# A change to a kernel

A Trainium2 kernel in raw Bass. Each change is traced through the code before it is run; then its result is given, and at the end why.

## The inputs

From the reference program:

~~~python
kernel_name = 'mk_decoder_postln_d1_seqx_r8_c48b53'
~~~

The reference program's inputs, by name, type and shape:

~~~text
x: float32 [64, 64, 256]
ctx_2048: float32 [64, 64, 256]
itok_BxS_0_1023: int32 [64, 64]
L0_attn_Wq: float32 [256, 2048]
L0_attn_Wk: float32 [256, 2048]
L0_attn_Wv: float32 [256, 2048]
L0_attn_Wproj: float32 [2048, 256]
L0_attn_q_rms_w: float32 [128]
L0_attn_k_rms_w: float32 [128]
L0_attn_subln_w: float32 [128]
L0_xattn_W_kvc: float32 [256, 64]
L0_xattn_W_dq: float32 [256, 96]
L0_xattn_W_uq: float32 [96, 2048]
L0_xattn_W_qr: float32 [96, 1024]
L0_xattn_W_uk: float32 [64, 2048]
L0_xattn_W_kr: float32 [64, 64]
L0_xattn_W_uv: float32 [64, 2048]
L0_xattn_W_o: float32 [2048, 256]
L0_ffn_w_gate: float32 [1024, 256]
L0_ffn_w_up: float32 [1024, 256]
L0_ffn_w_down: float32 [256, 1024]
~~~

## The kernel

This version passes the check below. Parts that the changes do not touch are left out, as marked.

~~~python
import concourse.bass as bass
from concourse import mybir
from concourse.alu_op_type import AluOpType as ALU
from contextlib import ExitStack
F32 = mybir.dt.float32
BF16 = mybir.dt.bfloat16
I32 = mybir.dt.int32
ACT = mybir.ActivationFunctionType
AX = mybir.AxisListType.X
P = 128
B, T, C = 64, 64, 256
TOK = B * T
H, D = 16, 128
CC = C // P
TILE = 512
NT = TOK // TILE
PB = TILE // P
NB = TOK // P
BT = TILE // T
KVC, QC, R = 64, 96, 64
HP = H // 2
DFF = 1024
FC = DFF // P
EPS = 1e-5
NEG = -1e30
EXP_LN = "natural_log_exp_and_others"
LOOKBACK = 8
MAGIC = 12582912.0
PASSES = ((0, 0), (0, 1), (1, 0))
def wait(eng, sem, count):
    if not isinstance(count, int) or count > 0:
        eng.wait_ge(sem, count)
def high(tile, rows, lo, hi):
    return tile[rows, lo:hi].bitcast(BF16)[:, 1::2]
def slots(eng, slot, heads, inner=NT, lags=4):
    last = heads * inner
    for j in range(inner):
        slot(0, j, j, lambda lag: lag <= j)
    with eng.Fori(1, heads) as h:
        for j in range(inner):
            slot(h, j, h * inner + j, lambda lag: True)
    for j in range(lags - 1):
        slot(heads, j, last + j, lambda lag: lag > j)
def at(tile, i):
    return tile[:, i] if isinstance(i, int) else tile[:, bass.ds(i, 1)].squeeze(1)
def build(nc, a, out):
    ctx = ExitStack()
    with ctx:
        def sem(name):
            return ctx.enter_context(nc.semaphore(name))
        def sb(name, shape, dt, where=ctx):
            return where.enter_context(nc.sbuf_tensor(name, shape, dt))
        X = sb("X", [P, NB, C], F32)
        ident = sb("ident", [P, P], F32)
        eps_col = sb("eps_col", [P, 1], F32)
        with ExitStack() as part:
            self_attention(nc, a, X, ident, eps_col, sem, lambda n, s, d: sb(n, s, d, part), part)
        with ExitStack() as part:
            layer_norm(nc, X, eps_col, sem, lambda n, s, d: sb(n, s, d, part), "ln1")
        with ExitStack() as part:
            cross_attention(nc, a, X, ident, sem, lambda n, s, d: sb(n, s, d, part), part)
        with ExitStack() as part:
            layer_norm(nc, X, eps_col, sem, lambda n, s, d: sb(n, s, d, part), "ln2")
        with ExitStack() as part:
            feed_forward(nc, a, X, ident, sem, lambda n, s, d: sb(n, s, d, part), part)
        with ExitStack() as part:
            layer_norm(nc, X, eps_col, sem, lambda n, s, d: sb(n, s, d, part), "ln3", out)
def self_attention(nc, a, X, ident, eps_col, sem, sb, part):
    W = sb("W", [P, 2, 3, CC, H * D], BF16)
    xT = sb("xT", [P, 2, CC, TOK], BF16)
    Wp = sb("Wp", [P, 2, H, C], BF16)
# ... lines 72 to 77 stand in the diff
        s_st = [sem("s_stage0"), sem("s_stage1")]
        s_hi, s_lo, s_scaled, s_w = sem("s_stage_hi"), sem("s_stage_lo"), sem("s_wproj_scaled"), sem("s_qkw")
        half = TOK // 2
        ROW = CC * H * D
        loads = []
        for i in range(2):
            loads.append((a["xT"].rearrange("(c p) t -> p c t", p=P)[:, :, i * half:(i + 1) * half],
                          [xT[:, k, :, i * half:(i + 1) * half] for k in range(2)], CC))
        for i, n in enumerate(("L0_attn_Wq", "L0_attn_Wk", "L0_attn_Wv")):
            loads.append((a[n].rearrange("(c p) n -> p c n", p=P), [W[:, k, i] for k in range(2)], CC))
        loads.append((a["L0_attn_Wproj"].rearrange("(h p) n -> p h n", p=P), [Wp[:, k] for k in range(2)], H))
        def staged(i):
            return stage[:, i % 2].rearrange("p (c n) -> p c n", c=loads[i][2])
        with nc.Block() as block:
            @block.sync
            def _(sp):
                for i, (src, _, _) in enumerate(loads):
                    if i >= 2:
                        sp.wait_ge(s_lo, i - 1)
                    sp.dma_start(staged(i), src).then_inc(s_st[i % 2], 16)
                    if i == 0:
                        for k, n in enumerate(("q_rms_w", "k_rms_w", "subln_w")):
                            sp.dma_start(qkw[:, k:k + 1], a["L0_attn_" + n].rearrange("(p o) -> p o", o=1)).then_inc(s_const, 16)
                        sp.dma_start(ident[:, :], a["ident"]).then_inc(s_const, 16)
                        sp.dma_start(bias[:, :, :], a["bias"].rearrange("p (h n) -> p h n", h=H)).then_inc(s_const, 16)
                sp.dma_start(X[:, :, :], a["x"].rearrange("(n p) c -> p n c", p=P)).then_inc(s_x, 16)
                sp.wait_ge(s_x, 16)
            @block.scalar
            def _(act):
                for i, (_, dst, _) in enumerate(loads):
                    act.wait_ge(s_st[i % 2], 16 * (i // 2 + 1))
                    if i == len(loads) - 1:
                        act.wait_ge(s_scaled, 1)
                    nc.scalar.activation(dst[0], staged(i), ACT.Copy).then_inc(s_hi, 1)
            @block.vector
# ... lines 113 to 118 stand in the diff
                for i, (_, dst, _) in enumerate(loads):
                    dve.wait_ge(s_st[i % 2], 16 * (i // 2 + 1))
                    if i == len(loads) - 1:
                        nc.vector.tensor_scalar(stage[:, i % 2], stage[:, i % 2], qkw[:, 2:3], None,
                                                ALU.mult).then_inc(s_scaled, 1)
                    dve.wait_ge(s_hi, i + 1)
# ... lines 125 to 153 stand in the diff
            def project(dst, w, h, tok):
                last = None
                for c in range(CC):
                    for i, (u, z) in enumerate(PASSES):
# ... lines 158 to 202 stand in the diff
                    for b in range(PB):
                        last = nc.tensor.matmul(pyP[:, b * P:(b + 1) * P], v[:, vb, b, :], probsT[:, b * P:(b + 1) * P],
                                                start=True, stop=True)
                    last.then_inc(s_y, 1)
                if has(0):
                    wait(pe, s_bias, n)
                    for b in range(PB):
                        for c in range(CC):
                            for i, (u, z) in enumerate(PASSES):
                                last = nc.tensor.matmul(svP[:, b * D:(b + 1) * D],
                                                        xT[:, u, c, j * TILE + b * P:j * TILE + (b + 1) * P],
# ... lines 214 to 316 stand in the diff
    mean, var = sb(tag + "_mean", [P, NB], F32), sb(tag + "_var", [P, NB], F32)
    gap, rstd, shift = sb(tag + "_gap", [P, NB], F32), sb(tag + "_rstd", [P, NB], F32), sb(tag + "_shift", [P, NB], F32)
    s_stats, s_small, s_ln, s_rstd, s_shift = (sem(f"{tag}_{n}") for n in ("stats", "small", "ln", "rstd", "shift"))
    s_dve, s_act, s_out = sem(tag + "_dve"), sem(tag + "_act"), sem(tag + "_out")
    own = PB // 2
    with nc.Block() as block:
        @block.vector
        def _(dve):
            with dve.Fori(0, NT) as j:
                for b in range(PB):
                    nc.vector.bn_stats(at(stats, j * PB + b), at(X, j * PB + b)).then_inc(s_stats, 1)
            dve.wait_ge(s_stats, NB)
            nc.vector.tensor_tensor(mean[:, :], stats[:, :, 1], stats[:, :, 4], ALU.add).then_inc(s_small, 1)
            nc.vector.tensor_tensor(gap[:, :], stats[:, :, 1], stats[:, :, 4], ALU.subtract).then_inc(s_small, 1)
            nc.vector.tensor_tensor(var[:, :], stats[:, :, 2], stats[:, :, 5], ALU.add).then_inc(s_small, 1)
            dve.wait_ge(s_small, 3)
            nc.vector.tensor_scalar(mean[:, :], mean[:, :], 0.5, None, ALU.mult).then_inc(s_small, 1)
            nc.vector.scalar_tensor_tensor(gap[:, :], gap[:, :], 0.25, gap[:, :], ALU.mult, ALU.mult).then_inc(s_small, 1)
            dve.wait_ge(s_small, 5)
            nc.vector.scalar_tensor_tensor(var[:, :], var[:, :], 1.0 / C, gap[:, :], ALU.mult, ALU.add).then_inc(s_small, 1)
            dve.wait_ge(s_rstd, 1)
            nc.vector.scalar_tensor_tensor(shift[:, :], mean[:, :], -1.0, rstd[:, :], ALU.mult, ALU.mult).then_inc(s_shift, 1)
            with dve.Fori(0, NT) as j:
                for b in range(own):
                    x = at(X, j * PB + b)
                    last = nc.vector.tensor_scalar(x, x, mean[:, bass.ds(j * PB + b, 1)], rstd[:, bass.ds(j * PB + b, 1)],
                                                   ALU.subtract, ALU.mult)
                last.then_inc(s_dve, 1)
        @block.scalar
        def _(act):
            nc.scalar.preload_act_table_set(EXP_LN)
            act.wait_ge(s_small, 6)
            nc.scalar.activation(rstd[:, :], var[:, :], ACT.Ln, bias=eps_col[:, :]).then_inc(s_ln, 1)
            act.wait_ge(s_ln, 1)
            nc.scalar.activation(rstd[:, :], rstd[:, :], ACT.Exp, scale=-0.5).then_inc(s_rstd, 1)
            act.wait_ge(s_shift, 1)
            with act.Fori(0, NT) as j:
                for b in range(own, PB):
                    x = at(X, j * PB + b)
                    last = nc.scalar.activation(x, x, ACT.Identity, bias=shift[:, bass.ds(j * PB + b, 1)],
                                                scale=rstd[:, bass.ds(j * PB + b, 1)])
                last.then_inc(s_act, 1)
        if out is not None:
            @block.sync
            def _(sp):
                dst = out.rearrange("(n p) c -> p n c", p=P)
                with sp.Fori(0, NT) as j:
                    sp.wait_ge(s_dve, j + 1)
                    sp.wait_ge(s_act, j + 1)
                    sp.dma_start(dst[:, bass.ds(j * PB, PB), :], X[:, bass.ds(j * PB, PB), :]).then_inc(s_out, 16)
                sp.wait_ge(s_out, 16 * NT)
def cross_attention(nc, a, X, ident, sem, sb, part):
    qc = sb("qc", [P, 2, TOK], BF16)
# ... lines 370 to 372 left out
    WB = sb("WB", [P, 2, HP, C], BF16)
    mask = sb("mask", [P, B, T], F32)
    tabs = sb("tabs", [P, 4, T], F32)
    s_setup = sem("x_setup")
    with ExitStack() as own:
        def tmp(name, shape, dt=F32):
            return own.enter_context(nc.sbuf_tensor(name, shape, dt))
        def ps(name, n=TILE):
            return own.enter_context(nc.psum_tensor(name, [P, n], F32))
# ... lines 382 to 387 left out
        wo = tmp("wo", [P, H, C])
# ... lines 389 to 391 left out
        s_ld, s_ctx = sem("x_loads"), sem("x_ctx")
        n_loads = 16
        with ExitStack() as fold:
            AP_ = fold.enter_context(nc.psum_tensor("foldA", [P, H * KVC], F32))
            BP_ = fold.enter_context(nc.psum_tensor("foldB", [P, HP * C], F32))
            s_A, s_B, s_whi, s_wlo, s_z, s_m = (sem("x_" + n) for n in ("A", "B", "whi", "wlo", "zero", "mask"))
# ... lines 398 to 407 left out
            with nc.Block() as block:
                @block.sync
                def _(sp):
# ... lines 411 to 421 left out
                    for dst, src in loads:
                        sp.dma_start(dst, src).then_inc(s_ld, 16)
# ... lines 424 to 430 left out
                def _(pe):
# ... lines 432 to 435 left out
                    for h in range(H):
                        o = KVC * (h % 2)
                        last = nc.tensor.matmul(BP_[o:o + KVC, (h // 2) * C:(h // 2 + 1) * C], uvT[:, h, :], wo[:, h, :], start=True, stop=True)
                    last.then_inc(s_B, 1)
                @block.scalar
                def _(act):
                    act.wait_ge(s_ld, 13 * 16)
                    act.wait_ge(s_z, 1)
                    for i, (src, dst) in enumerate(splits):
                        if src is foldA:
                            act.wait_ge(s_A, 1)
                        if src is foldB:
                            act.wait_ge(s_B, 1)
                        nc.scalar.activation(dst(0), src, ACT.Copy).then_inc(s_whi, 1)
                @block.vector
                def _(dve):
# ... lines 452 to 454 left out
                    nc.vector.tensor_tensor(mask[:, :, :], segf[:, :].unsqueeze(2).to_broadcast([P, B, T]),
                                            keys[:, :].unsqueeze(1).to_broadcast([P, B, T]), ALU.subtract).then_inc(s_m, 1)
                    dve.wait_ge(s_m, 2)
                    nc.vector.tensor_tensor(mask[:, :, :], mask[:, :, :], mask[:, :, :], ALU.mult).then_inc(s_m, 1)
                    dve.wait_ge(s_m, 3)
                    nc.vector.tensor_scalar(mask[:, :, :], mask[:, :, :], (LOOKBACK / 2) ** 2, NEG, ALU.is_gt, ALU.mult).then_inc(s_m, 1)
                    for i, (src, dst) in enumerate(splits):
                        dve.wait_ge(s_whi, i + 1)
                        nc.vector.tensor_tensor(dst(1), src, dst(0), ALU.subtract).then_inc(s_wlo, 1)
        kvP, krP, ksP, tkP, qcP = ps("kvP"), ps("krP"), ps("ksP"), ps("tkP"), ps("qcP")
        xtP = ps("xtP", CC * TILE)
        n_ = ("chi", "clo", "kv", "kf", "kr", "krr", "kss", "kf2", "khi", "klo", "tk", "tke", "xt", "xhi", "xlo", "qc", "qhi", "qlo", "krs")
        t_ = {n: sem("xp_" + n) for n in n_}
        with nc.Block() as block:
            @block.sync
            def _(sp):
                src = a["ctxT"].rearrange("(c p) t -> p c t", p=P)
                for j in range(NT):
                    if j:
                        sp.wait_ge(t_["clo"], j)
                    sp.dma_start(ctxf[:, :, :], src[:, :, j * TILE:(j + 1) * TILE]).then_inc(s_ctx, 16)
            @block.tensor
            def _(pe):
                for j in range(NT):
                    for c in range(CC):
                        for b in range(PB):
                            if c == 0 and b == 0 and j:
                                pe.wait_ge(t_["xlo"], j)
                            last = nc.tensor.transpose(xtP[:, c * TILE + b * P:c * TILE + (b + 1) * P],
                                                       X[:, j * PB + b, c * P:(c + 1) * P], ident[:, :])
# ... lines 485 to 488 left out
                    for c in range(CC):
                        for i, (u, z) in enumerate(PASSES):
# ... lines 491 to 495 left out
                    for b in range(PB):
                        for c in range(CC):
                            for i, (u, z) in enumerate(PASSES):
# ... lines 499 to 504 left out
                    for c in range(CC):
                        for i, (u, z) in enumerate(PASSES):
# ... lines 507 to 515 left out
            def _(act):
                for j in range(NT):
                    tok = slice(j * TILE, (j + 1) * TILE)
# ... lines 519 to 521 left out
                    nc.scalar.activation(ctxT[:, 0], ctxf[:, :, :], ACT.Copy).then_inc(t_["chi"], 1)
# ... lines 523 to 525 left out
                    nc.scalar.activation(x1T[:, 0], xtP[:, :].rearrange("p (c t) -> p c t", c=CC), ACT.Copy).then_inc(t_["xhi"], 1)
# ... lines 527 to 529 left out
                    nc.scalar.activation(kf[0:KVC, :], kvP[0:KVC, :], ACT.Copy).then_inc(t_["kf"], 1)
                    act.wait_ge(t_["tk"], j + 1)
                    tk = tkP[:, 0:PB * KVC].rearrange("p (b k) -> p b k", b=PB)
                    nc.scalar.activation(KV[0:T, j * PB:(j + 1) * PB, 0:KVC], tk[0:T], ACT.Copy)
                    nc.scalar.activation(KV[T:P, j * PB:(j + 1) * PB, KVC:P], tk[T:P], ACT.Copy).then_inc(t_["tke"], 1)
                    act.wait_ge(t_["qc"], j + 1)
                    nc.scalar.activation(qc[0:QC, 0, tok], qcP[0:QC, :], ACT.Copy).then_inc(t_["qhi"], 1)
                    act.wait_ge(t_["kf2"], j + 1)
                    nc.scalar.activation(kh[:, 0, tok], kf[:, :], ACT.Copy).then_inc(t_["khi"], 1)
            @block.vector
            def _(dve):
                def over_batches(k):
                    return tabs[R:P, k, :].unsqueeze(1).to_broadcast([R, BT, T])
                for j in range(NT):
                    tok = slice(j * TILE, (j + 1) * TILE)
                    dve.wait_ge(t_["chi"], j + 1)
                    nc.vector.tensor_tensor(ctxT[:, 1], ctxf[:, :, :], ctxT[:, 0], ALU.subtract).then_inc(t_["clo"], 1)
                    dve.wait_ge(t_["xhi"], j + 1)
                    nc.vector.tensor_tensor(x1T[:, 1], xtP[:, :].rearrange("p (c t) -> p c t", c=CC), x1T[:, 0], ALU.subtract).then_inc(t_["xlo"], 1)
                    dve.wait_ge(t_["qhi"], j + 1)
                    nc.vector.tensor_tensor(qc[0:QC, 1, tok], qcP[0:QC, :], qc[0:QC, 0, tok], ALU.subtract).then_inc(t_["qlo"], 1)
                    dve.wait_ge(t_["kr"], j + 1)
                    nc.vector.tensor_tensor(kf[R:P, :].rearrange("p (b t) -> p b t", t=T), krP[R:P, :].rearrange("p (b t) -> p b t", t=T),
                                            over_batches(2), ALU.mult).then_inc(t_["krr"], 1)
                    nc.vector.tensor_tensor(ksw[R:P, :].rearrange("p (b t) -> p b t", t=T), ksP[R:P, :].rearrange("p (b t) -> p b t", t=T),
                                            over_batches(3), ALU.mult).then_inc(t_["kss"], 1)
                    dve.wait_ge(t_["kss"], j + 1)
                    nc.vector.tensor_tensor(kf[R:P, :], kf[R:P, :], ksw[R:P, :], ALU.add).then_inc(t_["kf2"], 1)
                    dve.wait_ge(t_["khi"], j + 1)
                    nc.vector.tensor_tensor(kh[:, 1, tok], kf[:, :], kh[:, 0, tok], ALU.subtract).then_inc(t_["klo"], 1)
# ... lines 560 to 562 left out
    scores = sb("x_scores", [P, BT, T], F32)
    probs = sb("x_probs", [P, BT, T], F32)
    probsT = sb("x_probsT", [P, TILE], F32)
    ntop, total, inv = sb("x_ntop", [P, BT], F32), sb("x_total", [P, BT], F32), sb("x_inv", [P, BT], F32)
    oT = sb("oT", [P, TILE], F32)
    oTl = sb("oTl", [P, TILE], BF16)
    def ps(name, n=TILE):
        return part.enter_context(nc.psum_tensor(name, [P, n], F32))
    qP = [ps("xq0"), ps("xq1"), ps("xq2")]
    sP, ptP, oP = ps("xsP"), ps("xptP"), ps("xoP")
    projP = ps("xprojP", PB * C)
    s_q, s_s, s_pt, s_o, s_proj = (sem("c_" + n) for n in ("q", "s", "pt", "o", "proj"))
    s_rot, s_qh, s_ql, s_bias, s_top, s_exp, s_inv, s_norm = (sem("c_" + n) for n in ("rot", "qh", "ql", "bias", "top", "exp", "inv", "norm"))
    s_pte, s_oa, s_ov, s_ol, s_acc = (sem("c_" + n) for n in ("pte", "oa", "ov", "ol", "acc"))
# ... lines 577 to 581 left out
    with nc.Block() as block:
        @block.tensor
        def _(pe):
            def slot(g, j, n, has):
                if has(0):
                    wait(pe, s_rot, n)
                    for k in range(3):
                        for i, (u, z) in enumerate(PASSES):
                            last = nc.tensor.matmul(qP[k][:, :], at(WQ[:, u, :, k], g), qc[:, z, j * TILE:(j + 1) * TILE],
                                                    start=(i == 0), stop=(i == 2))
                        last.then_inc(s_q, 1)
                if has(1):
                    wait(pe, s_ql, n)
                    wait(pe, s_bias, n - 1)
                    jj, s = (j - 1) % NT, (j - 1) % 2
                    flat = qh[:, s].rearrange("p b i t -> p (b i t)")
                    for b in range(BT):
                        key = slice(jj * TILE + b * T, jj * TILE + (b + 1) * T)
                        for i, (u, z) in enumerate(PASSES):
                            q_part = flat[:, b * P:(b + 1) * P].bitcast(BF16)[:, 1::2] if u == 0 else qhl[:, s, b * P:(b + 1) * P]
                            last = nc.tensor.matmul(sP[:, b * T:(b + 1) * T], q_part, kh[:, z, key], start=(i == 0), stop=(i == 2))
                    last.then_inc(s_s, 1)
                if has(2):
                    wait(pe, s_norm, n - 1)
                    wait(pe, s_pte, n - 2)
                    for b in range(PB):
                        last = nc.tensor.transpose(ptP[:, b * P:(b + 1) * P], probs[:, 2 * b:2 * b + 2, :].rearrange("p b s -> p (b s)"), ident[:, :])
                    last.then_inc(s_pt, 1)
                if has(3):
                    wait(pe, s_ol, n - 2)
                    wait(pe, s_acc, n - 3)
                    wb = [at(WB[:, z], g if j >= 3 else g - 1) for z in range(2)]
                    for b in range(PB):
                        for i, (u, z) in enumerate(PASSES):
                            o_part = high(oT, slice(None), b * P, (b + 1) * P) if u == 0 else oTl[:, b * P:(b + 1) * P]
                            last = nc.tensor.matmul(projP[:, b * C:(b + 1) * C], o_part, wb[z], start=(i == 0), stop=(i == 2))
                    last.then_inc(s_proj, 1)
                if has(2):
                    wait(pe, s_pte, n - 1)
                    wait(pe, s_oa, n - 2)
                    wait(pe, s_ov, n - 2)
                    jj = (j - 2) % NT
                    for b in range(PB):
                        last = nc.tensor.matmul(oP[:, b * P:(b + 1) * P], KV[:, jj * PB + b, :], probsT[:, b * P:(b + 1) * P], start=True, stop=True)
# ... lines 626 to 628 left out
        def _(act):
            def slot(g, j, n, has):
                if has(2):
                    wait(act, s_pt, n - 1)
                    wait(act, s_o, n - 2)
                    nc.scalar.activation(probsT[:, :], ptP[:, :], ACT.Copy).then_inc(s_pte, 1)
                if has(1):
                    wait(act, s_top, n)
                    wait(act, s_inv, n - 1)
                    wait(act, s_pt, n - 1)
                    for b in range(BT):
                        last = nc.scalar.activation(probs[:, b, :], scores[:, b, :], ACT.Exp, bias=ntop[:, b:b + 1], accum_out=total[:, b:b + 1])
                    last.then_inc(s_exp, 1)
                if has(2):
                    wait(act, s_o, n - 1)
                    for dst, src in out_parts(0):
                        last = nc.scalar.activation(dst, src, ACT.Copy)
# ... lines 646 to 649 left out
        def _(dve):
            def slot(g, j, n, has):
                s = j % 2
                if has(2):
                    wait(dve, s_exp, n - 1)
                    nc.vector.reciprocal(inv[:, :], total[:, :]).then_inc(s_inv, 1)
                if has(0):
                    def cut(ap):
                        return ap.rearrange("p (b t) -> p b t", b=BT)
                    def tab(k, lo, hi):
                        return tabs[lo:hi, k, :].unsqueeze(1).to_broadcast([hi - lo, BT, T])
                    for i in range(2):
                        wait(dve, s_q, 3 * n + i + 1)
                        if i == 0:
                            wait(dve, s_s, n - 1)
                        nc.vector.tensor_tensor(qh[:, s, :, i, :], cut(qP[i][:, :]), tab(0, 0, P), ALU.mult)
                    wait(dve, s_q, 3 * n + 3)
                    wait(dve, s_qh, n)
                    nc.vector.tensor_tensor(turn[R:P, 0], cut(qP[2][R:P, :]), tab(1, R, P), ALU.mult)
                    nc.vector.tensor_tensor(turn[R:P, 1], cut(qP[2][0:R, :]), tab(1, 0, R), ALU.mult).then_inc(s_rot, 1)
                    wait(dve, s_rot, n + 1)
                    rope = qh[R:P, s].rearrange("p b i t -> p i b t")
                    nc.vector.tensor_tensor(rope, rope, turn[R:P, :, :, :], ALU.add).then_inc(s_qh, 1)
                if has(1):
                    jj = (j - 1) % NT
                    wait(dve, s_s, n)
                    nc.vector.tensor_tensor(scores[:, :, :], sP[:, :].rearrange("p (b s) -> p b s", b=BT), mask[:, jj * BT:(jj + 1) * BT, :], ALU.add).then_inc(s_bias, 1)
                    wait(dve, s_bias, n)
                    nc.vector.tensor_reduce(ntop[:, :], scores[:, :, :], AX, ALU.max, negate=True).then_inc(s_top, 1)
                if has(3):
                    acc = X[:, ((j - 3) % NT) * PB:((j - 3) % NT + 1) * PB, :]
                    wait(dve, s_proj, n - 2)
                    wait(dve, s_acc, n - 3)
                    nc.vector.tensor_tensor(acc, projP[:, :].rearrange("p (b c) -> p b c", b=PB), acc, ALU.add).then_inc(s_acc, 1)
                if has(2):
                    wait(dve, s_o, n - 1)
                    for dst, src in out_parts(KVC):
                        last = nc.vector.tensor_copy(dst, src)
# ... lines 688 to 690 left out
        def _(pool):
            def slot(g, j, n, has):
                if has(2):
                    wait(pool, s_inv, n - 1)
                    nc.gpsimd.tensor_tensor(probs[:, :, :], probs[:, :, :], inv[:, :].unsqueeze(2).to_broadcast([P, BT, T]), ALU.mult).then_inc(s_norm, 1)
                if has(3):
                    wait(pool, s_oa, n - 2)
                    wait(pool, s_ov, n - 2)
                    wait(pool, s_proj, n - 3)
                    nc.gpsimd.tensor_tensor(oTl[:, :], oT[:, :], high(oT, slice(None), 0, TILE), ALU.subtract).then_inc(s_ol, 1)
                if has(0):
                    s = j % 2
                    wait(pool, s_qh, n + 1)
                    wait(pool, s_s, n - 1)
                    flat = qh[:, s].rearrange("p b i t -> p (b i t)")
                    nc.gpsimd.tensor_tensor(qhl[:, s, :], flat, flat.bitcast(BF16)[:, 1::2], ALU.subtract).then_inc(s_ql, 1)
            slots(pool, slot, HP)
def feed_forward(nc, a, X, ident, sem, sb, part):
    wg, wu, wd = sb("wg", [P, CC, DFF], BF16), sb("wu", [P, CC, DFF], BF16), sb("wd", [P, FC, C], BF16)
# ... lines 710 to 715 left out
    with ExitStack() as own:
        def tmp(name, shape, dt=F32):
            return own.enter_context(nc.sbuf_tensor(name, shape, dt))
        wf = [tmp("wgf", [P, CC, DFF]), tmp("wuf", [P, CC, DFF]), tmp("wdf", [P, FC, C])]
        wq = [wg, wu, wd]
        ones = tmp("onesf", [P, P])
        sums = tmp("wsums", [P, 3])
        winv, xinv = tmp("winv", [P, 3]), tmp("xinv", [P, NB])
        xs, xq = tmp("xs", [P, NB, C]), tmp("xq", [P, NB, C], BF16)
        sumP = own.enter_context(nc.psum_tensor("wsumP", [P, TILE], F32))
        tP = [own.enter_context(nc.psum_tensor(f"xqP{i}", [P, CC * TILE], BF16)) for i in range(2)]
        s_ld, s_d, s_ones, s_sum, s_sumP, s_t, s_te, s_xq, s_id = (sem("fp_" + n) for n in ("ld", "dve", "ones", "sum", "sumP", "t", "te", "xq", "id"))
        with nc.Block() as block:
# ... lines 729 to 734 left out
            def _(dve):
# ... lines 736 to 740 left out
                nc.vector.memset(ones[:, :], 1.0).then_inc(s_ones, 1)
                nc.vector.memset(magic[:, :], MAGIC)
                nc.vector.tensor_copy(identb[:, :], ident[:, :]).then_inc(s_id, 1)
                then(nc.vector.tensor_reduce(xsc[:, :], X[:, :, :], AX, ALU.max, apply_absolute_value=True))
                then(nc.vector.tensor_scalar(xsc[:, :], xsc[:, :], EPS, 1.0 / 127.0, ALU.max, ALU.mult))
                then(nc.vector.reciprocal(xinv[:, :], xsc[:, :]))
                then(nc.vector.tensor_tensor(xs[:, :, :], X[:, :, :], xinv[:, :].unsqueeze(2).to_broadcast([P, NB, C]), ALU.mult))
                then(nc.vector.tensor_scalar(xs[:, :, :], xs[:, :, :], MAGIC, None, ALU.add))
                nc.vector.tensor_scalar(xq[:, :, :], xs[:, :, :], MAGIC, None, ALU.subtract).then_inc(s_xq, 1)
                dve.wait_ge(s_ld, 3 * 16)
                for k in range(3):
                    nc.vector.tensor_reduce(sums[:, k:k + 1], wf[k][:, :, :].rearrange("p a b -> p (a b)"), AX, ALU.add,
                                            apply_absolute_value=True).then_inc(s_sum, 1)
                dve.wait_ge(s_sumP, 1)
                then(nc.vector.tensor_scalar(wsc[:, :], sumP[:, 0:3], 1.0 / (C * DFF), EPS, ALU.mult, ALU.add))
                then(nc.vector.reciprocal(winv[:, :], wsc[:, :]))
                for k in range(3):
                    then(nc.vector.tensor_scalar(wf[k][:, :, :], wf[k][:, :, :], winv[:, k:k + 1], MAGIC, ALU.mult, ALU.add))
                    then(nc.vector.tensor_scalar(wf[k][:, :, :], wf[k][:, :, :], MAGIC, 1.0, ALU.subtract, ALU.min))
                    nc.vector.tensor_scalar(wq[k][:, :, :], wf[k][:, :, :], -1.0, None, ALU.max)
                nc.vector.tensor_scalar(gsc[:, :], xsc[:, :], wsc[:, 0:1], None, ALU.mult)
                nc.vector.tensor_scalar(usc[:, :], xsc[:, :], wsc[:, 1:2], None, ALU.mult)
            @block.tensor
            def _(pe):
# ... lines 765 to 776 left out
                nc.tensor.matmul(sumP[:, 0:3], ones[:, :], sums[:, :], start=True, stop=True).then_inc(s_sumP, 1)
            @block.scalar
            def _(act):
                for j in range(NT):
                    act.wait_ge(s_t, j + 1)
                    nc.scalar.activation(xqT[:, :, j * TILE:(j + 1) * TILE], tP[j % 2][:, :].rearrange("p (c t) -> p c t", c=CC), ACT.Copy).then_inc(s_te, 1)
    UN = 4
# ... lines 784 to 791 left out
    s_g, s_u, s_t, s_dn = (sem("f_" + n) for n in ("g", "u", "t", "dn"))
    s_sig, s_h, s_max, s_sc, s_inv, s_dsc, s_hm, s_hq, s_te, s_y = (sem("f_" + n) for n in ("sig", "h", "max", "sc", "inv", "dsc", "hm", "hq", "te", "y"))
    with nc.Block() as block:
        @block.tensor
        def _(pe):
            def slot(g, j, n, has):
                if has(0):
                    for w, dst, free, ready in ((wg, gP, s_sig, s_g), (wu, uP, s_h, s_u)):
                        wait(pe, free, n)
                        for f in range(DFF // TILE):
                            for c in range(CC):
                                x = xqT[:, c, n * P:(n + 1) * P] if isinstance(n, int) else xqT[:, c, bass.ds(n * P, P)]
                                last = nc.tensor.matmul(dst[:, f * TILE:(f + 1) * TILE], x, w[:, c, f * TILE:(f + 1) * TILE],
                                                        start=(c == 0), stop=(c == CC - 1))
                        last.then_inc(ready, 1)
                if has(2):
# ... lines 808 to 813 left out
                    wait(pe, s_y, n - 2)
                    for f in range(FC):
                        last = nc.tensor.matmul(dP[:, 0:C], hqT[:, f * P:(f + 1) * P], wd[:, f, :], start=(f == 0), stop=(f == FC - 1))
# ... lines 817 to 819 left out
        def _(act):
            def slot(g, j, n, has):
                if has(0):
                    wait(act, s_g, n + 1)
                    wait(act, s_h, n)
                    nc.scalar.activation(sig[:, :], gP[:, :], ACT.Sigmoid, scale=gsc[:, n:n + 1] if isinstance(n, int) else gsc[:, bass.ds(n, 1)]).then_inc(s_sig, 1)
                if has(1):
                    jj = (j - 1) % UN
                    wait(act, s_inv, n)
                    wait(act, s_hq, n - 1)
                    nc.scalar.activation(hm[:, :], hs[:, :], ACT.Identity, bias=magic[:, :], scale=hinv[:, jj:jj + 1]).then_inc(s_hm, 1)
                    wait(act, s_hm, n)
                    wait(act, s_t, n - 2)
                    nc.scalar.activation(hq[:, (j - 1) % 2, :], hm[:, :], ACT.Copy, bias=-MAGIC).then_inc(s_hq, 1)
            slots(act, slot, NB // UN, UN, 3)
        @block.vector
        def _(dve):
            def slot(g, j, n, has):
                if has(0):
# ... lines 839 to 841 left out
                    nc.vector.scalar_tensor_tensor(hs[:, :], uP[:, :], usc[:, n:n + 1] if isinstance(n, int) else usc[:, bass.ds(n, 1)], sig[:, :],
                                                   ALU.mult, ALU.mult).then_inc(s_h, 1)
                    wait(dve, s_h, n + 1)
                    nc.vector.tensor_reduce(hsc[:, j:j + 1], hs[:, :], AX, ALU.max, apply_absolute_value=True).then_inc(s_max, 1)
                    wait(dve, s_max, n + 1)
                    nc.vector.tensor_scalar(hsc[:, j:j + 1], hsc[:, j:j + 1], EPS, 1.0 / 127.0, ALU.max, ALU.mult).then_inc(s_sc, 1)
                    wait(dve, s_sc, n + 1)
                    nc.vector.reciprocal(hinv[:, j:j + 1], hsc[:, j:j + 1]).then_inc(s_inv, 1)
                    nc.vector.tensor_scalar(dsc[:, j:j + 1], hsc[:, j:j + 1], wsc[:, 2:3], None, ALU.mult).then_inc(s_dsc, 1)
                if has(2):
                    jj = (j - 2) % UN
# ... lines 853 to 858 left out
                    nc.vector.scalar_tensor_tensor(x, dP[:, 0:C], dsc[:, jj:jj + 1], x, ALU.mult, ALU.add).then_inc(s_y, 1)
            slots(dve, slot, NB // UN, UN, 3)
def constants():
# ... lines 862 to 866 left out
    bias = np.where(dist >= 0, -dist[:, None, :].transpose(1, 0, 2) * slopes[:, None, None], NEG)
    bias = np.where(same, bias, NEG).transpose(1, 0, 2).reshape(P, H * P)
# ... lines 869 to 872 left out
    one, scale = np.ones((KVC, T)), 1.0 / np.sqrt(D + R)
# ... lines 874 to 904 left out
~~~

## The check

Each version is built for the chip and then run in the instruction-level simulator with its race detector on. The run must end, and the outputs must be finite and agree with the reference within bounds. A version can fail by a data race, a semaphore race, a deadlock, NaN or inf, wrong values, a read of memory that it has not written, or a refusal by the build. The simulator fills memory that was never written with NaN and refuses most reads of bytes that still belong to an earlier tile. The race detector takes semaphore waits and drains, with what follows from them, as order. Queue order serves between TensorE's matmuls and transposes, except in the row-tile case below; on another engine it does not order a compute instruction's write after an earlier compute instruction's read, whatever the distance. It also counts as data races, when nothing orders them, two engines on one PSUM bank and 32-partition quadrant, reads included; two matmuls from different row tiles of one tiling mode into one bank and quadrant; and two Pool instructions in which different Q7 cores both read or both write the same 16 partitions, the cores being counted from each operand's start partition. A wait on an engine's compute instruction covers its earlier compute instructions. Most reads of SBUF or PSUM bytes last written under another tensor's name are refused, padding included.

## Change 1, to the kernel above

~~~diff
--- before.py
+++ after.py
@@ -72,6 +72,7 @@
     bias = sb("bias", [P, H, P], F32)
     qkw = sb("qkw", [P, 4], F32)
     ones = sb("ones", [P, P], BF16)
+    eps_qy = sb("eps_qy", [P, 2, 2 * PB], F32)
     with ExitStack() as own:
         stage = own.enter_context(nc.sbuf_tensor("stage", [P, 2, 2 * CC * TOK // 4], F32))
         s_const, s_x = sem("s_const"), sem("s_x")
@@ -113,6 +114,7 @@
             def _(dve):
                 nc.vector.memset(ones[:, :], 1.0)
                 nc.vector.memset(eps_col[:, :], EPS)
+                nc.vector.memset(eps_qy[:, :, :], EPS)
                 dve.wait_ge(s_const, 5 * 16)
                 nc.vector.scalar_tensor_tensor(qkw[:, 3:4], qkw[:, 0:1], D ** -0.5, qkw[:, 1:2],
                                                ALU.mult, ALU.mult).then_inc(s_w, 1)
@@ -125,29 +127,26 @@
                     nc.vector.tensor_tensor(dst[1], staged(i), dst[0], ALU.subtract).then_inc(s_lo, 1)
     q_sq, k_sq, y_sq = sb("q_sq", [P, TILE], F32), sb("k_sq", [P, TILE], F32), sb("y_sq", [P, TILE], F32)
     q_sql, k_sql, y_sql = sb("q_sql", [P, TILE], BF16), sb("k_sql", [P, TILE], BF16), sb("y_sql", [P, TILE], BF16)
-    rq, rk, ry = sb("rq", [P, TILE], F32), sb("rk", [P, TILE], F32), sb("ry", [P, TILE], F32)
-    qn, kn, yn = sb("qn", [P, TILE], F32), sb("kn", [P, TILE], F32), sb("yn", [P, TILE], F32)
-    ynl = sb("ynl", [P, TILE], BF16)
+    q, rk, kn = sb("q", [P, 2, TILE], F32), sb("rk", [P, TILE], F32), sb("kn", [P, TILE], F32)
+    y, yl = sb("y", [P, TILE], F32), sb("yl", [P, TILE], BF16)
     VB = 4
     v = sb("v", [P, VB, PB, D], F32)
     scores = sb("scores", [P, PB, P], F32)
     probs = sb("probs", [P, PB, P], F32)
     probsT = sb("probsT", [P, TILE], F32)
-    top, total, inv = sb("top", [P, PB], F32), sb("total", [P, PB], F32), sb("inv", [P, PB], F32)
+    ntop, total = sb("ntop", [P, PB], F32), sb("total", [P, PB], F32)
+    mean_sq, r = sb("mean_sq", [P, 2 * PB], F32), sb("r", [P, 2 * PB], F32)
     def ps(name, n=TILE):
         return part.enter_context(nc.psum_tensor(name, [P, n], F32))
-    qP, kP, qssP, kssP, svP, pyP = ps("qP"), ps("kP"), ps("qssP"), ps("kssP"), ps("svP"), ps("pyP")
+    qP, kP, kssP, svP, pyP, qyssP = ps("qP"), ps("kP"), ps("kssP"), ps("svP"), ps("pyP"), ps("qyssP")
     projP = ps("projP", PB * C)
-    yssP = projP[:, 0:TILE]
     s_q, s_k, s_v, s_s, s_pt, s_y, s_proj = (sem("a_" + n) for n in ("q", "k", "v", "s", "pt", "y", "proj"))
     s_qss, s_kss, s_yss = sem("a_qss"), sem("a_kss"), sem("a_yss")
     s_qsq, s_ksq, s_ysq = sem("a_qsq"), sem("a_ksq"), sem("a_ysq")
     s_qsql, s_ksql, s_ysql = sem("a_qsql"), sem("a_ksql"), sem("a_ysql")
-    s_qln, s_kln, s_yln = sem("a_qln"), sem("a_kln"), sem("a_yln")
-    s_rq, s_rk, s_ry = sem("a_rq"), sem("a_rk"), sem("a_ry")
-    s_qn, s_kn, s_yn, s_ynl = sem("a_qn"), sem("a_kn"), sem("a_yn"), sem("a_ynl")
-    s_ve, s_pte, s_bias, s_top, s_sub, s_exp = (sem("a_" + n) for n in ("ve", "pte", "bias", "top", "sub", "exp"))
-    s_total, s_inv, s_norm, s_acc = sem("a_total"), sem("a_inv"), sem("a_norm"), sem("a_acc")
+    s_kln, s_rk, s_kn, s_mean, s_rln, s_r = (sem("a_" + n) for n in ("kln", "rk", "kn", "mean", "rln", "r"))
+    s_qe, s_ve, s_ye, s_yl, s_pte = (sem("a_" + n) for n in ("qe", "ve", "ye", "yl", "pte"))
+    s_bias, s_top, s_exp, s_eps, s_acc = (sem("a_" + n) for n in ("bias", "top", "exp", "eps", "acc"))
     with nc.Block() as block:
         @block.tensor
         def _(pe):
@@ -158,45 +157,54 @@
                         last = nc.tensor.matmul(dst[:, :], W[:, u, w, c, bass.ds(h * D, D)], xT[:, z, c, tok],
                                                 start=(c == 0 and i == 0), stop=(c == CC - 1 and i == 2))
                 return last
-            def square_sum(dst, sq, low):
-                nc.tensor.matmul(dst, ones[:, :], high(sq, slice(None), 0, TILE), start=True, stop=False)
-                return nc.tensor.matmul(dst, ones[:, :], low[:, :], start=False, stop=True)
+            def row_square_sums(col, sq, low):
+                last = None
+                for b in range(PB):
+                    for i, part_ in enumerate((high(sq, slice(None), b * P, (b + 1) * P), low[:, b * P:(b + 1) * P])):
+                        last = nc.tensor.matmul(qyssP[:, col + b:col + b + 1], part_, ones[:, 0:1], start=(i == 0), stop=(i == 1))
+                return last
             def slot(h, j, n, has):
                 tok = slice(j * TILE, (j + 1) * TILE)
                 if has(0):
-                    wait(pe, s_qn, n)
+                    wait(pe, s_qe, n)
                     project(qP, 0, h, tok).then_inc(s_q, 1)
                     wait(pe, s_kn, n)
                     project(kP, 1, h, tok).then_inc(s_k, 1)
+                if has(3):
+                    wait(pe, s_ysql, n - 2)
+                    wait(pe, s_mean, n - 1)
+                    row_square_sums(PB, y_sq, y_sql).then_inc(s_yss, 1)
                 if has(1):
-                    wait(pe, s_qn, n)
+                    wait(pe, s_qe, n)
                     wait(pe, s_kn, n)
                     wait(pe, s_ve, n)
                     for b in range(PB):
                         blk = slice(b * P, (b + 1) * P)
-                        last = nc.tensor.matmul(svP[:, blk], qn[:, blk], kn[:, blk], start=True, stop=True)
+                        last = nc.tensor.matmul(svP[:, blk], q[:, (j - 1) % 2, blk], kn[:, blk], start=True, stop=True)
                     last.then_inc(s_s, 1)
                 if has(2):
-                    wait(pe, s_norm, n - 1)
-                    wait(pe, s_yn, n - 2)
+                    wait(pe, s_exp, n - 1)
+                    wait(pe, s_ye, n - 2)
                     for b in range(PB):
                         last = nc.tensor.transpose(pyP[:, b * P:(b + 1) * P], probs[:, b, :], ident[:, :])
                     last.then_inc(s_pt, 1)
                 if has(3):
-                    wait(pe, s_ynl, n - 2)
+                    wait(pe, s_yl, n - 2)
                     wait(pe, s_acc, n - 3)
                     wp = [at(Wp[:, z], h if j >= 3 else h - 1) for z in range(2)]
                     for b in range(PB):
                         for i, (u, z) in enumerate(PASSES):
-                            y_part = high(yn, slice(None), b * P, (b + 1) * P) if u == 0 else ynl[:, b * P:(b + 1) * P]
+                            y_part = high(y, slice(None), b * P, (b + 1) * P) if u == 0 else yl[:, b * P:(b + 1) * P]
                             last = nc.tensor.matmul(projP[:, b * C:(b + 1) * C], y_part, wp[z],
                                                     start=(i == 0), stop=(i == 2))
                     last.then_inc(s_proj, 1)
                 if has(0):
                     wait(pe, s_qsql, n + 1)
-                    square_sum(qssP[:, :], q_sq, q_sql).then_inc(s_qss, 1)
+                    wait(pe, s_mean, n)
+                    row_square_sums(0, q_sq, q_sql).then_inc(s_qss, 1)
                     wait(pe, s_ksql, n + 1)
-                    square_sum(kssP[:, :], k_sq, k_sql).then_inc(s_kss, 1)
+                    nc.tensor.matmul(kssP[:, :], ones[:, :], high(k_sq, slice(None), 0, TILE), start=True, stop=False)
+                    nc.tensor.matmul(kssP[:, :], ones[:, :], k_sql[:, :], start=False, stop=True).then_inc(s_kss, 1)
                 if has(2):
                     wait(pe, s_pte, n - 1)
                     vb = (j - 2) % VB
@@ -214,103 +222,115 @@
                                                         W[:, z, 2, c, bass.ds(h * D, D)],
                                                         start=(c == 0 and i == 0), stop=(c == CC - 1 and i == 2))
                     last.then_inc(s_v, 1)
-                if has(2):
-                    wait(pe, s_ysql, n - 1)
-                    wait(pe, s_acc, n - 2)
-                    square_sum(yssP, y_sq, y_sql).then_inc(s_yss, 1)
             slots(pe, slot, H)
         @block.scalar
         def _(act):
-            def rsqrt_mean(r, ss, ready, count, s_ln, s_r):
-                wait(act, ready, count)
-                nc.scalar.activation(r[:, :], ss, ACT.Ln, bias=eps_col[:, :], scale=1.0 / D).then_inc(s_ln, 1)
-                wait(act, s_ln, count)
-                nc.scalar.activation(r[:, :], r[:, :], ACT.Exp, scale=-0.5).then_inc(s_r, 1)
             def slot(h, j, n, has):
-                if has(3):
-                    wait(act, s_yn, n - 3)
-                    rsqrt_mean(ry, yssP, s_yss, n - 2, s_yln, s_ry)
                 if has(0):
                     wait(act, s_q, n + 1)
+                    wait(act, s_qss, n)
                     nc.scalar.activation(q_sq[:, :], qP[:, :], ACT.Square).then_inc(s_qsq, 1)
+                    wait(act, s_s, n - 1)
+                    nc.scalar.activation(q[:, j % 2, :], qP[:, :], ACT.Copy).then_inc(s_qe, 1)
                     wait(act, s_k, n + 1)
+                    wait(act, s_kss, n)
                     nc.scalar.activation(k_sq[:, :], kP[:, :], ACT.Square).then_inc(s_ksq, 1)
+                if has(1) or has(3):
+                    cols = slice(0 if has(1) else PB, 2 * PB if has(3) else PB)
+                    wait(act, s_mean, n)
+                    wait(act, s_bias, n - 1)
+                    wait(act, s_acc, n - 3)
+                    nc.scalar.activation(r[:, cols], mean_sq[:, cols], ACT.Ln).then_inc(s_rln, 1)
+                    wait(act, s_rln, n)
+                    nc.scalar.activation(r[:, cols], r[:, cols], ACT.Exp, scale=-0.5).then_inc(s_r, 1)
                 if has(2):
                     wait(act, s_pt, n - 1)
+                    wait(act, s_y, n - 2)
                     nc.scalar.activation(probsT[:, :], pyP[:, :], ACT.Copy).then_inc(s_pte, 1)
-                if has(0):
-                    wait(act, s_qn, n)
-                    rsqrt_mean(rq, qssP[:, :], s_qss, n + 1, s_qln, s_rq)
+                if has(1):
+                    wait(act, s_top, n)
+                    wait(act, s_pt, n - 1)
+                    wait(act, s_eps, n - 1)
+                    for b in range(PB):
+                        last = nc.scalar.activation(probs[:, b, :], scores[:, b, :], ACT.Exp, bias=ntop[:, b:b + 1], accum_out=total[:, b:b + 1])
+                    last.then_inc(s_exp, 1)
+                if has(0):
+                    wait(act, s_kss, n + 1)
+                    wait(act, s_kn, n)
+                    nc.scalar.activation(rk[:, :], kssP[:, :], ACT.Ln, bias=eps_col[:, :], scale=1.0 / D).then_inc(s_kln, 1)
+                    wait(act, s_kln, n + 1)
+                    nc.scalar.activation(rk[:, :], rk[:, :], ACT.Exp, scale=-0.5).then_inc(s_rk, 1)
                 if has(2):
                     wait(act, s_y, n - 1)
+                    wait(act, s_yss, n - 2)
                     nc.scalar.activation(y_sq[:, :], pyP[:, :], ACT.Square).then_inc(s_ysq, 1)
-                if has(0):
-                    wait(act, s_kn, n)
-                    rsqrt_mean(rk, kssP[:, :], s_kss, n + 1, s_kln, s_rk)
-                if has(1):
-                    wait(act, s_sub, n)
-                    wait(act, s_pt, n - 1)
-                    nc.scalar.activation(probs[:, :, :], scores[:, :, :], ACT.Exp).then_inc(s_exp, 1)
+                    wait(act, s_proj, n - 2)
+                    nc.scalar.activation(y[:, :], pyP[:, :], ACT.Copy).then_inc(s_ye, 1)
             nc.scalar.preload_act_table_set(EXP_LN)
             slots(act, slot, H)
         @block.vector
         def _(dve):
             def slot(h, j, n, has):
                 if has(1):
-                    wait(dve, s_rk, n)
-                    nc.vector.scalar_tensor_tensor(kn[:, :], kP[:, :], qkw[:, 3:4], rk[:, :], ALU.mult, ALU.mult).then_inc(s_kn, 1)
                     wait(dve, s_v, n)
                     nc.vector.tensor_copy(v[:, (j - 1) % VB], svP[:, :].rearrange("p (b d) -> p b d", b=PB)).then_inc(s_ve, 1)
-                if has(2):
-                    wait(dve, s_exp, n - 1)
-                    nc.vector.tensor_reduce(total[:, :], probs[:, :, :], AX, ALU.add).then_inc(s_total, 1)
-                    wait(dve, s_total, n - 1)
-                    nc.vector.reciprocal(inv[:, :], total[:, :]).then_inc(s_inv, 1)
-                if has(3):
-                    wait(dve, s_ry, n - 2)
-                    nc.vector.tensor_tensor(yn[:, :], pyP[:, :], ry[:, :], ALU.mult).then_inc(s_yn, 1)
-                if has(0):
-                    wait(dve, s_ksq, n + 1)
-                    wait(dve, s_kss, n)
-                    nc.vector.tensor_tensor(k_sql[:, :], k_sq[:, :], high(k_sq, slice(None), 0, TILE), ALU.subtract).then_inc(s_ksql, 1)
+                if has(1) or has(3):
+                    cols = slice(0 if has(1) else PB, 2 * PB if has(3) else PB)
+                    if has(1):
+                        wait(dve, s_qss, n)
+                    if has(3):
+                        wait(dve, s_yss, n - 2)
+                        wait(dve, s_eps, n - 2)
+                    wait(dve, s_rln, n - 1)
+                    nc.vector.scalar_tensor_tensor(mean_sq[:, cols], qyssP[:, cols], 1.0 / D, eps_qy[:, (j - 1) % 2, cols],
+                                                   ALU.mult, ALU.add).then_inc(s_mean, 1)
                 if has(1):
                     row = at(bias, h if j >= 1 else h - 1)
                     wait(dve, s_s, n)
-                    nc.vector.tensor_tensor(scores[:, :, :], svP[:, :].rearrange("p (b s) -> p b s", b=PB),
-                                            row.unsqueeze(1).to_broadcast([P, PB, P]), ALU.add).then_inc(s_bias, 1)
+                    wait(dve, s_r, n)
+                    wait(dve, s_exp, n - 1)
+                    for b in range(PB):
+                        last = nc.vector.scalar_tensor_tensor(scores[:, b, :], svP[:, b * P:(b + 1) * P], r[:, b:b + 1], row, ALU.mult, ALU.add)
+                    last.then_inc(s_bias, 1)
                     wait(dve, s_bias, n)
-                    nc.vector.tensor_reduce(top[:, :], scores[:, :, :], AX, ALU.max).then_inc(s_top, 1)
+                    nc.vector.tensor_reduce(ntop[:, :], scores[:, :, :], AX, ALU.max, negate=True).then_inc(s_top, 1)
                 if has(3):
                     jj = (j - 3) % NT
-                    acc = X[:, jj * PB:(jj + 1) * PB, :]
                     wait(dve, s_proj, n - 2)
+                    wait(dve, s_r, n)
                     wait(dve, s_acc, n - 3)
-                    nc.vector.tensor_tensor(acc, projP[:, :].rearrange("p (b c) -> p b c", b=PB), acc, ALU.add).then_inc(s_acc, 1)
-                if has(0):
-                    wait(dve, s_rq, n + 1)
-                    nc.vector.tensor_tensor(qn[:, :], qP[:, :], rq[:, :], ALU.mult).then_inc(s_qn, 1)
+                    for b in range(PB):
+                        acc = X[:, jj * PB + b, :]
+                        last = nc.vector.scalar_tensor_tensor(acc, projP[:, b * C:(b + 1) * C], r[:, PB + b:PB + b + 1], acc, ALU.mult, ALU.add)
+                    last.then_inc(s_acc, 1)
+                if has(1):
+                    wait(dve, s_exp, n)
+                    wait(dve, s_mean, n)
+                    nc.vector.scalar_tensor_tensor(eps_qy[:, (j - 1) % 2, PB:2 * PB], total[:, :], EPS, total[:, :], ALU.mult, ALU.mult).then_inc(s_eps, 1)
+                if has(0):
+                    wait(dve, s_rk, n + 1)
+                    wait(dve, s_s, n)
+                    nc.vector.scalar_tensor_tensor(kn[:, :], kP[:, :], qkw[:, 3:4], rk[:, :], ALU.mult, ALU.mult).then_inc(s_kn, 1)
             slots(dve, slot, H)
         @block.gpsimd
         def _(pool):
+            def low_part(dst, src):
+                return nc.gpsimd.tensor_tensor(dst[:, :], src[:, :], high(src, slice(None), 0, TILE), ALU.subtract)
             def slot(h, j, n, has):
-                if has(2):
-                    wait(pool, s_inv, n - 1)
-                    nc.gpsimd.tensor_tensor(probs[:, :, :], probs[:, :, :], inv[:, :].unsqueeze(2).to_broadcast([P, PB, P]), ALU.mult).then_inc(s_norm, 1)
                 if has(3):
-                    wait(pool, s_yn, n - 2)
+                    wait(pool, s_ysq, n - 2)
+                    wait(pool, s_yss, n - 3)
+                    low_part(y_sql, y_sq).then_inc(s_ysql, 1)
+                    wait(pool, s_ye, n - 2)
                     wait(pool, s_proj, n - 3)
-                    nc.gpsimd.tensor_tensor(ynl[:, :], yn[:, :], high(yn, slice(None), 0, TILE), ALU.subtract).then_inc(s_ynl, 1)
+                    low_part(yl, y).then_inc(s_yl, 1)
                 if has(0):
                     wait(pool, s_qsq, n + 1)
                     wait(pool, s_qss, n)
-                    nc.gpsimd.tensor_tensor(q_sql[:, :], q_sq[:, :], high(q_sq, slice(None), 0, TILE), ALU.subtract).then_inc(s_qsql, 1)
-                if has(1):
-                    wait(pool, s_top, n)
-                    nc.gpsimd.tensor_tensor(scores[:, :, :], scores[:, :, :], top[:, :].unsqueeze(2).to_broadcast([P, PB, P]), ALU.subtract).then_inc(s_sub, 1)
-                if has(2):
-                    wait(pool, s_ysq, n - 1)
-                    wait(pool, s_yss, n - 2)
-                    nc.gpsimd.tensor_tensor(y_sql[:, :], y_sq[:, :], high(y_sq, slice(None), 0, TILE), ALU.subtract).then_inc(s_ysql, 1)
+                    low_part(q_sql, q_sq).then_inc(s_qsql, 1)
+                    wait(pool, s_ksq, n + 1)
+                    wait(pool, s_kss, n)
+                    low_part(k_sql, k_sq).then_inc(s_ksql, 1)
             slots(pool, slot, H)
 def layer_norm(nc, X, eps_col, sem, sb, tag, out=None):
     stats = sb(tag + "_stats", [P, NB, 6], F32)
~~~

### Trace

1. The hunks, in order.
- New SBUF tensor `eps_qy` [P, 2, 8] F32.
- DVE memset of `eps_qy` to EPS in the staging block.
- SBUF: `rq`, `ry`, `qn`, `yn`, `ynl`, `top`, `inv` go; `q` (two slots), `y`, `yl`, `ntop`, `mean_sq`, `r` come. PSUM: `qssP` and the `yssP` alias go, `qyssP` comes. The semaphore list is rebuilt (`s_qe`, `s_ye`, `s_yl`, `s_mean`, `s_rln`, `s_r`, `s_eps`).
- PE: q and y square sums become token-per-partition columns of `qyssP`; scores use unnormalised `q`; transposes wait on `s_exp`; projection uses `y`/`yl`.
- PE: the y square sum leaves the slot's end and moves to `has(3)`.
- ACT: copies `q` and `y`, makes `r` by Ln/Exp, and runs four Exps with `bias=ntop` and `accum_out`.
- DVE: makes `mean_sq`, scales scores and projection by `r`, and writes `eps_qy` from `total`.
- Pool: only the four low parts remain.

2. Space. PSUM: `qP, kP, kssP, svP, pyP, qyssP` take one bank each, and `projP` with 4*256 = 1024 fp32 takes two. That is 8 of 8. SBUF: six [P,512] F32 tensors become five (`q` counts two), saving 2 KiB against under 200 bytes of small additions. It fits.

3. Operands. `row_square_sums` has stationary [128,128] bf16 and moving `ones[:, 0:1]` bf16, giving a [128,1] fp32 column with token on partition. The DVE `scalar_tensor_tensor` calls have one tensor in PSUM and the other in SBUF; their [P,1] scalars from `r` lie in SBUF. Pool touches no PSUM. All start at partition 0. `ones` and `eps_qy` are memset in the earlier block under the same names. Legal.

4. Does `start=True` on one `qyssP` column damage another? The Trainium skill's PSUM page states that `first_mm` clears bits, not data. Each column's two matmuls are adjacent in PE order, so no open group is cut. The column values stay.

5. `qyssP` bank sharing between PE and DVE. `s_mean` rises once in each slot n = 1..130. The DVE read in slot n follows `wait(dve, s_qss, n)` and `wait(dve, s_yss, n - 2)`. PE's q write in slot n follows `wait(pe, s_mean, n)`, and its y write follows `wait(pe, s_mean, n - 1)`. At n=5: DVE's 4th mean ends, PE writes q item 4 and then in slot 5 y item 2, `s_yss` reaches 3, and DVE reads. In slots 1 and 2 there is no y write and DVE reads columns 0:4. No overlap.

6. `eps_qy` parity. Item n-1 is written in slot n at `(j - 1) % 2` and read in slot n+2, which has the same parity. The read waits `s_eps` n-2, and the later write waits `s_mean` n. Columns 0:4 stay EPS. The value is EPS*total², which turns mean(y²)+EPS*total² into the right rms for unnormalised y. The mathematics holds, and q's factor applied per row on the scores is also right.

7. Buffer reuse. `q[:, j % 2]` in slot n was last read by scores of item n-2, in slot n-1; `wait(act, s_s, n - 1)` covers this. `q_sq` is guarded by `s_qss` n, `k_sq` by `s_kss` n, `y_sq` by `s_yss` n-2, `y` by `s_proj` n-2. Since `s_qss`, `s_kss`, `s_yss` and `s_proj` themselves follow Pool's low parts, Pool's reads are covered as well. `probs` is guarded by `s_pt` n-1, `total` by `s_eps` n-1, `scores` and `ntop` by `s_exp` n-1. `rk` waits `s_kn` n and `kn` waits `s_s` n. `mean_sq` waits `s_rln` n-1. No race appears.

8. PSUM banks. `qP` is read by ACT only, and PE waits `s_qe` n. `kP` is read by ACT, then by DVE after `s_rk` n+1, which follows ACT's Square. `pyP` is read by ACT only: PE's y matmul waits `s_pte` n-1 and the next transposes wait `s_ye` n-2. `svP`: PE scores wait `s_ve` n, and v matmuls wait `s_bias` n. `projP` waits `s_acc` n-3. These close.

9. Cycle in a middle slot, n=20? ACT does q and k, then needs `s_mean` 20. DVE needs `s_v` 20 (PE slot 19), `s_qss` 20 (PE slot 19), `s_yss` 18 (PE slot 20, after the projections, needing `s_ysql` 18 from Pool slot 20, fed by ACT slot 19). Then `s_r` 20, DVE scores, `s_top` 20, ACT Exp. PE transposes need `s_exp` 19. Projection needs `s_yl` 18, from Pool slot 20 and ACT slot 19. `s_kss` 21 follows `s_mean` 20 and Pool's `s_ksql` 21. ACT makes `rk`, then DVE makes `kn`. No cycle.

10. Tail slots. `slots` runs `slot(heads, j, last + j, lambda lag: lag > j)` with lags 4 and last = 16*8 = 128. Slot 128 has lags 1,2,3; slot 129 has 2,3; slot 130 has only 3. Do all waits under `if has(1) or has(3)` have enough increments there?
- ACT: `wait(act, s_mean, n)` at 130 needs 130. DVE's mean runs in slots 1..130, so this is met.
- ACT: `wait(act, s_bias, n - 1)` at 130 needs 129. `last.then_inc(s_bias, 1)` stands under DVE's `if has(1)`: 7 times in the first phase (j = 1..7), 15*8 = 120 in the Fori, once in slot 128. Total 128.
- At 129 the same wait needs 128 and passes. At 130 it needs 129 against a final value of 128.

11. Could another increment supply the missing one? `s_bias` in this function is incremented only by that DVE line, and the cross-attention one is a separate semaphore, `c_bias`. The wait is unguarded by `has(1)`, and `wait` issues it for any positive integer. ACT therefore stops in slot 130. DVE in slot 130 has passed its mean (`s_yss` 128, `s_eps` 128, `s_rln` 129 all met) and `s_proj` 128, then waits `s_r` 130, which only ACT's blocked Exp could give. The block never ends.

12. Remaining tail waits. DVE `s_eps` n-2 = 128 at 130 is met by 128 increments, PE `s_exp` n-1 = 128 at 129 is met, and `s_acc` n-3 = 127 at 130 is met. Only the `s_bias` wait is short.

13. Weighing. No race, illegal operand or wrong value was found ahead of the last slot. The `s_bias` shortfall is certain on every schedule, as 129 is asked of a semaphore that ends at 128. The forecast is a hang at the end of self-attention, with ACT on `s_bias` and DVE on `s_r`.

Verdict before the run: it deadlocks (chance of passing: 3 in 100).

### Result

The version deadlocked.

~~~text
DeadlockException: Deadlock detected!
simulate(): machine quiescent with 5 timeline(s) still parked — deadlock:
  The program has branches, so an instruction said to be still to come may never run.
  Core 0: ACT is stuck at I-2326 (EventSemaphore, just before kernel.py:243): a_bias (Sem135) is 128 and must be >= 129. Everything found on this core that adds to it has run; DVE I-2806 (TensorScalarPtr, kernel.py:293) is the last in program order.
  Core 0: PE is stuck at I-3069 (EventSemaphore, just after kernel.py:198): barrier_Pool_Activation_PE_DVE_SP_release (Sem97) is 0 and must be >= 1. PL I-3076 (EventSemaphore) would add 4, but comes 1 instruction after I-3075, where PL is stuck; 8 more instructions would add to it.
  Core 0: SP is stuck at I-3073 (EventSemaphore): barrier_Pool_Activation_PE_DVE_SP_release (Sem97) is 0 and must be >= 1. PL I-3076 (EventSemaphore) would add 4, but comes 1 instruction after I-3075, where PL is stuck; 8 more instructions would add to it.
  Core 0: PL is stuck at I-3075 (EventSemaphore, just after kernel.py:318): barrier_Pool_Activation_PE_DVE_SP_gather (Sem96) is 2 and must be >= 4. SP I-3250 (Drain, just before kernel.py:443) would add 1, but comes 1 instruction after I-3073, where SP is stuck; 33 more instructions would add to it.
  Core 0: DVE is stuck at I-2836 (EventSemaphore, just before kernel.py:304): a_r (Sem129) is 129 and must be >= 130. ACT I-2329 (Activation, kernel.py:245) would add 1, but comes 2 instructions after I-2326, where ACT is stuck.
~~~

## Trying a fix

Steps 10 and 11 found it: ACT's unguarded `wait(act, s_bias, n - 1)` is the stop at `a_bias` 128 of 129; DVE's `a_r` 129 of 130 follows. That wait protects only `r[:, 0:PB]`, so it belongs under `has(1)`; `s_acc` protects the upper columns.

~~~diff
--- before.py
+++ after.py
@@ -239,5 +239,6 @@
                     cols = slice(0 if has(1) else PB, 2 * PB if has(3) else PB)
                     wait(act, s_mean, n)
-                    wait(act, s_bias, n - 1)
+                    if has(1):
+                        wait(act, s_bias, n - 1)
                     wait(act, s_acc, n - 3)
                     nc.scalar.activation(r[:, cols], mean_sq[:, cols], ACT.Ln).then_inc(s_rln, 1)
~~~

The wait stays in slots 1 to 128, asking at most 127. In slots 129 and 130 ACT writes, of `r`, only `r[:, PB:2 * PB]`, whose last readers `wait(act, s_acc, n - 3)` covers, so no race opens. ACT then raises `s_r` to 130 and DVE finishes its last projection. Buffers and counts elsewhere are unchanged. The remaining risk is a wrong value or an ordering fault that the hang hid in slot 130 or later. Chance of passing: 90 in 100.

The patched version passed the check.

The run confirms that the block ends and that the hang hid no fault that the check catches; the patched version was not run on a chip. The patch cures the fault and keeps the whole change. It gives up no overlap, since no order is added. In slot 1 the call asks for a count of 0, for which `wait` issues nothing.

## Why change 1 failed

A wait must ask for no more than the count that its semaphore can still reach; that count follows from the code's own `slots`. Before the change, each of ACT's waits stood under a single lag and asked for a count that was reached. The merged `has(1) or has(3)` block also runs in slots 129 and 130, where `has(1)` is false and `s_bias` no longer rises, while the count asked for still grows with `n`. A chip would hang too: the Trainium skill's page on hangs names unsatisfiable semaphore waits as a usual cause.

The trace in hindsight. The forecast was right, by the real cause. Step 10 decided it by counting increments through the tail slots, and step 11 named the partner stall of DVE.

Step 3 is too broad in one sentence: the `scalar_tensor_tensor` that writes `eps_qy` reads `total[:, :]` twice, both from SBUF, and not every [P,1] scalar comes from `r` (`kn` takes `qkw[:, 3:4]`). Those operands are legal too, so the step's conclusion stands.

The result settles that DVE's waits ahead of its stop in slot 130 were met. The pass of the patched version settles, for the simulator, the doubts of steps 4 to 9 on `qyssP`, `eps_qy` parity and buffer reuse.

To carry over. When a change merges work of several pipeline lags under one `has(1) or has(3)` condition, compare what each wait inside it asks for in the last drain slots with the highest count that its semaphore can reach by then. A semaphore that is incremented under only one of those lags can stop rising earlier than the block stops running.
